# A change to a kernel

A Trainium2 kernel in raw Bass. Each change is traced through the code before it is run; then its result is given, and at the end why.

## The inputs

From the reference program:

~~~python
kernel_name = 'mk_decoder_postln_d1_seqx_r8_88a288'
~~~

The reference program's inputs, by name, type and shape:

~~~text
x: float32 [32, 64, 128]
ctx_1024: float32 [32, 64, 128]
mask_BxS2_fk1: float32 [32, 64]
L0_attn_W_aiv: float32 [128, 3072]
L0_attn_decay_bias: float32 [1024]
L0_attn_W_mix: float32 [1024, 128]
L0_attn_b_mix: float32 [128]
L0_xattn_Wp: float32 [128, 128]
L0_xattn_bp: float32 [128]
L0_ffn_routing_W: float32 [8, 128]
L0_ffn_expert_bias: float32 [8]
L0_ffn_sW1: float32 [128, 64]
L0_ffn_sb1: float32 [64]
L0_ffn_sW2: float32 [64, 128]
L0_ffn_sb2: float32 [128]
L0_ffn_rW1: float32 [8, 128, 64]
L0_ffn_rb1: float32 [8, 64]
L0_ffn_rW2: float32 [8, 64, 128]
L0_ffn_rb2: float32 [8, 128]
~~~

## The kernel

This version passes the check below. Parts that the changes do not touch are left out, as marked.

~~~python
import concourse.bass as bass
from concourse import mybir
from contextlib import ExitStack
def decoder_layer(nc, x, ctx_in, mask, w_aiv, decay_bias, w_mix, b_mix, wp, bp, routing_w,
                  expert_bias, s_w1, s_b1, s_w2, s_b2, r_w1, r_b1, r_w2, r_b2, out):
    F32, BF16, U32 = mybir.dt.float32, mybir.dt.bfloat16, mybir.dt.uint32
    ALU, ACT, AXX = mybir.AluOpType, mybir.ActivationFunctionType, mybir.AxisListType.X
    B, S, D = x.shape
    P = 128
    SEQ_T = P // S
    TILES = B * S // P
    TG = 4
    GROUPS = TILES // TG
    TOK = TG * P
    SEQ_G = TG * SEQ_T
    REC = w_mix.shape[0]
    CT = REC // P
    PAD = S + 1
    LEN = SEQ_G * PAD
    NH = 16
    DK = D // NH
    HH = NH // 2
    PAIRS = HH // 2
    UNITS = 2 * TG
    VC = DK + 1
    E, HID = r_b1.shape
    MT = E * HID // P
# ... lines 28 to 30 left out
    with ExitStack() as stack:
        def sb(name, shape, dt=F32):
            return stack.enter_context(nc.sbuf_tensor(name, shape, dt))
        def sem(name):
            return stack.enter_context(nc.semaphore(name))
        x_nat = sb("x_nat", [P, TILES, D])
        ctx_nat = sb("ctx_nat", [P, TILES, D])
        ctx_key = sb("ctx_key", [P, B, D])
# ... lines 39 to 47 left out
        NV = CT + MT + 1 + TILES
# ... lines 49 to 52 left out
        mask_key = sb("mask_key", [P, B])
# ... lines 54 to 56 left out
        bias_bc = sb("bias_bc", [P, 2 * D + E])
        ones_row = sb("ones_row", [1, P])
        ident = sb("ident", [P, P])
        kmask = sb("kmask", [P, HH])
        sel = sb("sel", [E + 1, MT, P])
        ind = sb("ind", [SEQ_T, P], BF16)
        iota_i = sb("iota_i", [P, TG * E], mybir.dt.int32)
        iota_f = sb("iota_f", [P, TG, E])
        restart = sb("restart", [P, LEN])
        xT = sb("xT", [P, TILES * P])
        cT = sb("cT", [P, TILES, P])
        a_buf = sb("a_buf", [P, CT, LEN])
        q_buf = sb("q_buf", [P, CT, LEN])
# ... lines 70 to 81 stand in the diff
        rden = sb("rden", [P, 2, NH])
        rdenm = sb("rdenm", [P, 2, NH])
# ... lines 84 to 90 stand in the diff
        top_i = sb("top_i", [P, TG, 8], U32)
        top_f = sb("top_f", [P, TG, 8])
        rt = [sb(f"rt{n}", [P, TG, E]) for n in range(12)]
        cf = sb("cf", [P, TG, E + 1])
        cfT = sb("cfT", [E + 1, TOK])
# ... lines 96 to 102 stand in the diff
        ZA, ZI, ZV, SC, TR, PV, CB, MX = bank
        x_in = [sem(f"x_in{g}") for g in range(GROUPS)]
        ctx_in_s = [sem(f"ctx_in{g}") for g in range(GROUPS)]
        key_in = sem("key_in")
        waiv_in = [sem(f"waiv_in{n}") for n in range(4)]
        small_in = sem("small_in")
        w_in = sem("w_in")
        out_done = sem("out_done")
# ... lines 111 to 115 left out
        prep_copied = sem("prep_copied")
        xb_made = sem("xb_made")
        za_ready, zi_ready, zv_ready = sem("za_ready"), sem("zi_ready"), sem("zv_ready")
        a_made, i_made, a2_made, s_made = sem("a_made"), sem("i_made"), sem("a2_made"), sem("s_made")
        a_clamped, iv_made, g_made = sem("a_clamped"), sem("iv_made"), sem("g_made")
        sig_made, u_made, h_made = sem("sig_made"), sem("u_made"), sem("h_made")
# ... lines 122 to 128 left out
        x1T_ready, x1T_made = sem("x1T_ready"), sem("x1T_made")
        kexp_made, v2_made = sem("kexp_made"), sem("v2_made")
        score_ready, max_made, shifted = sem("score_ready"), sem("max_made"), sem("shifted")
        exp_made, pT_ready, pT_made, pv_ready = sem("exp_made"), sem("pT_ready"), sem("pT_made"), sem("pv_ready")
# ... lines 133 to 135 left out
        x2T_ready, x2T_made = sem("x2T_ready"), sem("x2T_made")
        lg_ready, lg_made = sem("lg_ready"), sem("lg_made")
        top_made, topi_made, topf_made = sem("top_made"), sem("topi_made"), sem("topf_made")
        nabs_made, expl_made, ln1p_made = sem("nabs_made"), sem("expl_made"), sem("ln1p_made")
        route_step = sem("route_step")
        sp_made, act_made, cf_made = sem("sp_made"), sem("act_made"), sem("cf_made")
        cfT_ready, cfT_made = sem("cfT_ready"), sem("cfT_made")
# ... lines 143 to 148 left out
        PREP = ["vec", "mask", "x0", "wp", "rw", "bias"] + [f"x{g}" for g in range(1, GROUPS)] + \
               [f"c{g}" for g in range(GROUPS)]
        prep_at = lambda name: PREP.index(name) + 1
        prep_bank = lambda n: (SC, MX, TR, PV)[n % 4]
        PREP_BIAS, PREP_ALL = prep_at("bias"), len(PREP)
        PREP_X = [prep_at(f"x{g}") for g in range(GROUPS)]
        EARLY = prep_at("x0")
        SMALL = 12
# ... lines 157 to 163 stand in the diff
        tile = lambda ap, t: ap[:, t * P:(t + 1) * P]
        def head_start(engine, *sems):
            for s in sems:
                engine.sem_inc(s, 1)
        def groups(body, engine):
            body(0, None, None)
            body(1, 0, None)
            with engine.Fori(2, GROUPS) as i:
                body(i, i - 1, i - 2)
            body(None, GROUPS - 1, GROUPS - 2)
            body(None, None, GROUPS - 1)
        first = lambda g: isinstance(g, int) and g == 0
        block = stack.enter_context(nc.Block())
        @block.sync
        def _(sp):
            sp.sem_inc(out_done, 16)
# ... lines 180 to 207 left out
        def _(pool):
# ... lines 209 to 217 left out
            for half in range(2):
# ... lines 219 to 222 left out
                step(nc.gpsimd.affine_select(out=km, in_=km, compare_op=ALU.is_ge, fill=0.0, base=DK - 1,
                                             pattern=[[DK, HH]], channel_multiplier=-1))
            step(nc.gpsimd.memset(sel[:, :, :], 0.0))
            nc.gpsimd.affine_select(out=sel[:, :, :].rearrange("e m (b h) -> e m b h", b=2),
                                    in_=sel[:, :, :].rearrange("e m (b h) -> e m b h", b=2),
                                    compare_op=ALU.not_equal, fill=1.0, base=0,
                                    pattern=[[-2, MT], [-1, 2], [0, HID]], channel_multiplier=1).then_inc(const_made, 1)
            step(nc.gpsimd.memset(ind[:, :], 0.0))
            nc.gpsimd.affine_select(out=ind[:, :].rearrange("b (c q) -> b c q", c=SEQ_T),
                                    in_=ind[:, :].rearrange("b (c q) -> b c q", c=SEQ_T),
                                    compare_op=ALU.not_equal, fill=1.0, base=0,
                                    pattern=[[-1, SEQ_T], [0, S]], channel_multiplier=1).then_inc(const_made, 1)
            nc.gpsimd.iota(iota_i[:, :], pattern=[[0, TG], [1, E]], base=0, channel_multiplier=0).then_inc(const_made, 1)
            for n in range(TG):
# ... lines 237 to 269 stand in the diff
                name, to = PREP[n], prep_bank(n)
                if n >= 4:
                    pe.wait_ge(prep_copied, n - 3)
                if name == "vec":
                    pe.wait_ge(small_in, 16 * SMALL)
                    pe.wait_ge(dve_const, 1)
                    last = nc.tensor.transpose(to[:, 0:NV], vec_rows[:, :], ident[0:NV, 0:NV])
                elif name == "mask":
                    last = nc.tensor.transpose(to[:, 0:B], mask_rows[:, :, :].rearrange("b c s -> b (c s)"), ident[0:B, 0:B])
                elif name == "wp":
                    last = nc.tensor.transpose(to[:, 0:D], wp_nat[:, :], ident[:, :])
                elif name == "rw":
                    last = nc.tensor.transpose(to[:, 0:E], rw_nat[:, :], ident[0:E, 0:E])
                elif name == "bias":
                    pe.wait_ge(dve_const, 2)
                    last = nc.tensor.matmul(to[:, 0:2 * D + E], ones_row[:, :], row_bias[:, :], start=True, stop=True)
                else:
                    src, came = (x_nat, x_in) if name[0] == "x" else (ctx_nat, ctx_in_s)
                    g = int(name[1:])
                    pe.wait_ge(came[g], 16)
                    for t in range(TG):
                        last = nc.tensor.transpose(tile(to, t), src[:, g * TG + t, :], ident[:, :])
                last.then_inc(prep_tr, 1)
            def project(g, ct):
                if first(g):
                    pe.wait_ge(waiv_in[ct // 2], 16)
                for p, (z, ready) in enumerate(((ZA, za_ready), (ZI, zi_ready), (ZV, zv_ready))):
                    if not (first(g) and ct == 0):
                        pe.wait_ge((a_made, i_made, iv_made)[p], g * CT + ct)
                    nc.tensor.matmul(z[:, :], waiv_sb[:, p, ct * P:(ct + 1) * P], xT[:, bass.ds(g * TOK, TOK)],
                                     start=True, stop=True).then_inc(ready, 1)
            def mix(gA, gC, ct):
# ... lines 302 to 310 left out
                last = nc.tensor.matmul(CB[:, :], wmix_sb[:, ct, :], states, start=(ct == 0), stop=(ct == CT - 1))
                if ct == CT - 1:
                    last.then_inc(mix_ready, 1)
            def turn_mix(g):
                pe.wait_ge(mixT_made, g + 1)
                for t in range(TG):
                    last = nc.tensor.transpose(tile(CB, t), tile(mixT, t), ident[:, :])
                last.then_inc(mix_turned, 1)
            def scores(g, u):
                t, half = divmod(u, 2)
                if u == 0:
                    pe.wait_ge(x1T_made, g + 1)
                if half == 0:
                    pe.wait_ge(kexp_made, g * TG + t + 1)
                if u:
                    pe.wait_ge(shifted, g * UNITS + u)
                elif not first(g):
                    pe.wait_ge(res_made[2], g)
                pe.nop(nofuse=True)
                nc.tensor.matmul(SC[:, :], ind[:, :],
                                 key_bias[:, bass.ds(g * TG + t, 1), :].to_broadcast([SEQ_T, HH, S]),
                                 start=True, stop=False, skip_group_check=True)
                rows = slice(half * S, (half + 1) * S)
                for b in range(SEQ_T):
                    last = nc.tensor.matmul(SC[b * S:(b + 1) * S, :], x1T[rows, t * P + b * S:t * P + (b + 1) * S],
                                            kexp[t % 2][rows, :, b * S:(b + 1) * S],
                                            start=False, stop=True, skip_group_check=True)
                last.then_inc(score_ready, 1)
            def turn_probs(g, u):
# ... lines 340 to 346 stand in the diff
                pe.wait_ge(pT_made, g * UNITS + u + 1 + 1)
                if half == 0:
                    pe.wait_ge(v2_made, 2 * (g * TG + t + 1) + 1)
                    pe.wait_ge(attn_made, g * TG + t + 1)
                for p in range(PAIRS):
                    pair = half * PAIRS + p
                    for b in range(SEQ_T):
                        last = nc.tensor.matmul(PV[b * S:(b + 1) * S, pair * 2 * VC:(pair + 1) * 2 * VC],
                                                probT[u % 2][:, p * P + b * S:p * P + (b + 1) * S],
                                                v2[t][:, b, pair, :], start=True, stop=True)
                last.then_inc(pv_ready, 1)
            def turn(to, src):
                for t in range(TG):
                    last = nc.tensor.transpose(tile(to, t), src[:, t, :], ident[:, :])
# ... lines 361 to 365 left out
            def out_proj(g):
                pe.wait_ge(attnT_made, g + 1)
                pe.wait_ge(shifted, g * UNITS + UNITS)
                for t in range(TG):
                    nc.tensor.matmul(tile(SC, t), ones_row[:, :], row_bias[:, D:2 * D], start=True, stop=False)
                    last = nc.tensor.matmul(tile(SC, t), tile(attnT, t), wpT[:, :], start=False, stop=True)
                last.then_inc(wp_ready, 1)
            def turn_x2(g):
                pe.wait_ge(xn_made[2], g * TG + TG + 1)
                pe.wait_ge(res_made[3], g + 1)
                turn(MX, x2).then_inc(x2T_ready, 1)
            def logits(gB, g):
                pe.wait_ge(x2T_made, g + 1)
                if gB is not None:
                    pe.wait_ge(res_made[1], gB + 1)
                for t in range(TG):
                    last = nc.tensor.matmul(CB[:, t * E:(t + 1) * E], tile(x2T, t), rwT[:, :], start=True, stop=True)
                last.then_inc(lg_ready, 1)
            def hidden(g, m):
                width = P if m < MT else HID
                if m == 1:
                    pe.wait_ge(lg_made, g + 1)
                elif m >= 2:
                    pe.wait_ge(silu_made, g * (MT + 1) + m - 1 + 1)
                nc.tensor.matmul((MX, CB)[m % 2][0:width, :], w1_sb[:, m * P:m * P + width], x2T[:, :],
                                 start=True, stop=True).then_inc(hid_ready, 1)
            def turn_cf(g):
                pe.wait_ge(cf_made, g + 1)
                pe.wait_ge(silu_made, g * (MT + 1) + MT + 1)
                for t in range(TG):
                    last = nc.tensor.transpose(CB[0:E + 1, t * P:(t + 1) * P], cf[:, t, :], ident[:, :])
                last.then_inc(cfT_ready, 1)
            def spread_cf(g, m):
                if m == 0:
                    pe.wait_ge(cfT_made, g + 1)
                else:
                    pe.wait_ge(hw_made, g * MT + m + 1)
                nc.tensor.matmul(CB[:, :], sel[:, m, :], cfT[:, :], start=True, stop=True).then_inc(cb_ready, 1)
            def experts_out(g, parts):
                for part in parts:
# ... lines 406 to 409 left out
                    for t in range(TG):
                        if part == 0:
                            lhsT, rhs = tile(cfT, t), b2_sb[:, :]
                        elif part == 1:
                            lhsT, rhs = tile(hs[0:HID, MT, :], t), w2_sb[0:HID, MT, :]
                        else:
                            lhsT, rhs = tile(hw[:, part - 2, :], t), w2_sb[:, part - 2, :]
                        last = nc.tensor.matmul(tile(MX, t), lhsT, rhs, start=(part == 0 and t == 0),
                                                stop=(part == MT + 1), skip_group_check=True)
                    if part == MT + 1:
                        last.then_inc(y_ready, 1)
            def turn_x1(g):
                pe.wait_ge(xn_made[1], g * TG + TG + 1)
                if first(g):
                    pe.wait_ge(prep_copied, PREP_ALL)
                else:
                    pe.wait_ge(attnT_made, g)
# ... lines 427 to 498 stand in the diff
                mixes(6)
                if Bs:
                    out_proj(gB)
                mixes(7)
                if A:
                    turn_mix(gA)
            head_start(pe, score_ready, pT_ready, pv_ready, attnT_ready, x1T_ready)
# ... lines 506 to 509 left out
            pe.wait_ge(prep_copied, EARLY)
            groups(iteration, pe)
        @block.scalar
        def _(act):
# ... lines 514 to 529 left out
            def prep_copy(n):
                name, src = PREP[n], prep_bank(n)
                dst = {"vec": vec[:, :], "mask": mask_key[:, :], "wp": wpT[:, :], "rw": rwT[:, :], "bias": bias_bc[:, :]}.get(name)
                if dst is None:
                    g = int(name[1:])
                    dst = xT[:, g * TOK:(g + 1) * TOK] if name[0] == "x" else flat(cT[:, g * TG:(g + 1) * TG, :])
                act.wait_ge(prep_tr, n + 1)
                nc.scalar.activation(dst, src[:, 0:dst.shape[1]], ACT.Copy).then_inc(prep_copied, 1)
            def gates(g, ct):
                act.wait_ge(za_ready, g * CT + ct + 1)
                if not first(g):
                    act.wait_ge(h_made, (g - 1) * CT + ct + 1)
                nc.scalar.activation(seqs(a_buf, ct), toks(ZA[:, :]), ACT.Sigmoid, bias=vec[:, ct:ct + 1]).then_inc(a_made, 1)
                act.wait_ge(zi_ready, g * CT + ct + 1)
# ... lines 544 to 560 stand in the diff
                nc.scalar.activation(probT[u % 2][:, :], TR[:, :], ACT.Copy).then_inc(pT_made, 1)
            def deviation(n, g):
                act.wait_ge(mv_made[n], g * TG + TG)
                act.wait_ge(rstd_made[n], g + 1)
                nc.scalar.activation(norm_sb[n][2][:, :], norm_sb[n][1][:, :, 1], ACT.Sqrt,
                                     bias=eps_col[:, :]).then_inc(dev_made[n], 1)
            def iteration(gA, gB, gC):
                A, Bs, C = gA is not None, gB is not None, gC is not None
                if C:
# ... lines 570 to 623 stand in the diff
                    deviation(3, gC)
                if A:
                    act.wait_ge(mix_ready, gA + 1)
                    if Bs:
                        act.wait_ge(score_ready, (gB + 1) * UNITS + 1)
                    nc.scalar.activation(mixT[:, :], CB[:, :], ACT.Copy).then_inc(mixT_made, 1)
            def silu(g, m):
                width = P if m < MT else HID
                act.wait_ge(hid_ready, g * (MT + 1) + m + 1)
                nc.scalar.activation(hs[0:width, m, :], (MX, CB)[m % 2][0:width, :], ACT.Silu,
                                     bias=vec[0:width, R_B1 + m:R_B1 + m + 1]).then_inc(silu_made, 1)
            for n in range(EARLY):
                prep_copy(n)
            act.wait_ge(prep_copied, EARLY)
# ... lines 638 to 640 left out
        def _(dve):
# ... lines 642 to 658 left out
            def clamp_gate(g, ct):
                dve.wait_ge(a_made, g * CT + ct + 1)
                nc.vector.tensor_scalar(seqs(a_buf, ct), seqs(a_buf, ct), TINY, 1.0, ALU.max, ALU.min).then_inc(a_clamped, 1)
                dve.wait_ge(i_made, g * CT + ct + 1)
                dve.wait_ge(zv_ready, g * CT + ct + 1)
                nc.vector.tensor_tensor(iv_buf[:, ct, :], ZV[:, :], iv_buf[:, ct, :], ALU.mult).then_inc(iv_made, 1)
            def scan_decay(g, ct):
                dve.wait_ge(a_clamped, g * CT + ct + 1)
                if not first(g) and ct == 0:
                    dve.wait_ge(mix_ready, g)
                nc.vector.tensor_tensor_scan(h_buf[:, ct, :], a_buf[:, ct, :], restart[:, :], 0.0,
                                             ALU.mult, ALU.add).then_inc(g_made, 1)
            def scan_state(g, ct):
                at = g * CT + ct + 1
                dve.wait_ge(s_made, at)
                dve.wait_ge(iv_made, at)
                nc.vector.scalar_tensor_tensor(seqs(q_buf, ct), seqs(q_buf, ct), CLAMP, toks(iv_buf[:, ct, :]),
                                               ALU.max, ALU.mult).then_inc(sig_made, 1)
                dve.wait_ge(sig_made, at)
                dve.wait_ge(g_made, at)
                nc.vector.scalar_tensor_tensor(q_buf[:, ct, :], h_buf[:, ct, :], 1.0, q_buf[:, ct, :],
                                               ALU.min, ALU.mult).then_inc(u_made, 1)
                dve.wait_ge(u_made, at)
                nc.vector.tensor_tensor_scan(h_buf[:, ct, :], a_buf[:, ct, :], q_buf[:, ct, :], 0.0,
                                             ALU.mult, ALU.add).then_inc(h_made, 1)
            def shift(g, u):
                s3 = lambda a: a.rearrange("p (h k) -> p h k", k=S)
# ... lines 686 to 693 stand in the diff
                pv = PV[:, 0:NH * VC].rearrange("p (h c) -> p h c", c=VC)
                dve.wait_ge(pv_ready, g * UNITS + 2 * t + 2 + 1)
                nc.vector.reciprocal(rden[:, t % 2, :], pv[:, :, DK]).then_inc(rden_made, 1)
                dve.wait_ge(rden_made, g * TG + t + 1)
                dve.wait_ge(maskq_made, g + 1)
                nc.vector.tensor_scalar(rdenm[:, t % 2, :], rden[:, t % 2, :], mask_q[:, t:t + 1], None,
                                        ALU.mult).then_inc(rdenm_made, 1)
# ... lines 701 to 703 left out
                nc.vector.tensor_tensor(attn[:, t, :].rearrange("p (h c) -> p h c", c=DK), pv[:, :, 0:DK],
                                        rdenm[:, t % 2, :].unsqueeze(2).to_broadcast([P, NH, DK]),
                                        ALU.mult).then_inc(attn_made, 1)
# ... lines 707 to 716 left out
            def normalise(n, g, r, xn):
                st, mv, ln, rs = norm_sb[n]
                dve.wait_ge(dev_made[n], g + 2)
                nc.vector.reciprocal(rs[:, :], ln[:, :]).then_inc(rstd_made[n], 1)
                dve.wait_ge(rstd_made[n], g + 2)
                for t in range(TG):
                    nc.vector.tensor_scalar(xn[:, t, :], r[:, t, :], mv[:, t, 0:1], rs[:, t:t + 1],
# ... lines 724 to 739 stand in the diff
                last.then_inc(res_made[2], 1)
                stats(2, g, r2)
            def route_logits(g):
                dve.wait_ge(lg_ready, g + 1)
                nc.vector.tensor_tensor(lg[:, :, :], CB[:, 0:TG * E].rearrange("p (t e) -> p t e", e=E),
                                        bias_bc[:, None, 2 * D:].to_broadcast([P, TG, E]), ALU.add).then_inc(lg_made, 1)
                dve.wait_ge(lg_made, g + 1)
                nc.vector.scalar_tensor_tensor(rt[0][:, :, :], lg[:, :, :], -1.0, lg[:, :, :], ALU.mult, ALU.min).then_inc(nabs_made, 1)
# ... lines 748 to 756 left out
            def route_log(g):
# ... lines 758 to 773 left out
            def route_softplus(g):
                dve.wait_ge(ln1p_made, g + 1)
                dve.wait_ge(route_step, g * ROUTE + 5)
                nc.vector.tensor_tensor(rt[3][:, :, :], rt[3][:, :, :], rc[:, :, :], ALU.mult).then_inc(pick_step, 1)
                dve.wait_ge(pick_step, g * PICK + 4)
                nc.vector.tensor_tensor(rt[3][:, :, :], rt[3][:, :, :], rt[11][:, :, :], ALU.add).then_inc(pick_step, 1)
                dve.wait_ge(pick_step, g * PICK + 5)
                nc.vector.tensor_tensor(rt[3][:, :, :], rt[3][:, :, :], e[:, :, :], ALU.mult).then_inc(pick_step, 1)
                dve.wait_ge(pick_step, g * PICK + 6)
                nc.vector.scalar_tensor_tensor(rt[8][:, :, :], lg[:, :, :], 0.0, rt[3][:, :, :], ALU.max, ALU.add).then_inc(sp_made, 1)
            def route_combine(g):
                dve.wait_ge(act_made, g + 1)
                nc.vector.tensor_tensor(cf[:, :, 0:E], rt[9][:, :, :], rt[10][:, :, :], ALU.mult).then_inc(cf_made, 1)
            def weigh(g, m):
                dve.wait_ge(cb_ready, g * MT + m + 1)
                dve.wait_ge(silu_made, g * (MT + 1) + m + 1 + 1)
# ... lines 790 to 799 stand in the diff
                if C:
                    normalise(2, gC, r2, x2)
                if Bs:
# ... lines 803 to 853 stand in the diff
                    residual2(gB)
                if A:
                    residual1(gA)
                if C:
                    norm3(gC)
            groups(iteration, dve)
# ... lines 860 to 881 left out
~~~

## The check

Each version is built for the chip and then run in the instruction-level simulator with its race detector on. The run must end, and the outputs must be finite and agree with the reference within bounds. A version can fail by a data race, a semaphore race, a deadlock, NaN or inf, wrong values, a read of memory that it has not written, or a refusal by the build. The simulator fills memory that was never written with NaN and refuses most reads of bytes that still belong to an earlier tile.

## Change 1, to the kernel above

~~~diff
--- before.py
+++ after.py
@@ -70,12 +70,13 @@
         h_buf = sb("h_buf", [P, CT, LEN])
         iv_buf = sb("iv_buf", [P, CT, TOK])
         r1 = sb("r1", [P, TG, D])
-        x1 = sb("x1", [P, TG, D])
+        x1 = r1
         x1T = sb("x1T", [P, TOK])
         mixT = x1T
         kexp = [sb(f"kexp{n}", [P, HH, P]) for n in range(2)]
         v2 = [sb(f"v2{n}", [P, SEQ_T, HH, 2 * VC]) for n in range(TG)]
-        prob = [sb(f"prob{n}", [P, HH * S]) for n in range(2)]
+        PB = 4
+        prob = [sb(f"prob{n}", [P, HH * S]) for n in range(PB)]
         probT = [sb(f"probT{n}", [P, HH * S]) for n in range(2)]
         smax = sb("smax", [P, 2, HH])
         mask_q = sb("mask_q", [P, TG])
@@ -84,7 +85,7 @@
         attn = sb("attn", [P, TG, D])
         attnT = sb("attnT", [P, TOK])
         r2 = sb("r2", [P, TG, D])
-        x2 = sb("x2", [P, TG, D])
+        x2 = r2
         x2T = sb("x2T", [P, TOK])
         lg = sb("lg", [P, TG, E])
         top = sb("top", [P, TG, 8])
@@ -96,7 +97,7 @@
         hs = sb("hs", [P, MT + 1, TOK])
         hw = ctx_nat[:, :, :].rearrange("p (m t) d -> p m (t d)", m=MT)
         r3 = sb("r3", [P, TG, D])
-        y_out = sb("y_out", [P, TG, D])
+        y_out = r3
         norm_sb = {n: (sb(f"st{n}", [P, TG, 6]), sb(f"mv{n}", [P, TG, 2]),
                        sb(f"ln{n}", [P, TG]), sb(f"rstd{n}", [P, TG])) for n in (1, 2, 3)}
         bank = [stack.enter_context(nc.psum_tensor(f"bank{n}", [P, 512], F32)) for n in range(8)]
@@ -157,7 +158,6 @@
         DVE_CONSTS = 8
         ROUTE = 5
         PICK = 6
-        SQRT_AT = ((), (0, 1, 2, 3), (4, 5), (6, 7))
         seqs = lambda buf, ct: buf[:, ct, :].rearrange("p (s k) -> p s k", k=PAD)[:, :, 1:PAD]
         flat = lambda ap: ap.rearrange("p t d -> p (t d)")
         toks = lambda ap: ap.rearrange("p (s k) -> p s k", k=S)
@@ -237,33 +237,52 @@
                 step(nc.gpsimd.memset(v2[n][:, :, :, :], 0.0))
                 step(nc.gpsimd.memset(v2[n][0:S, :, :, DK:VC], 1.0))
                 step(nc.gpsimd.memset(v2[n][S:P, :, :, VC + DK:2 * VC], 1.0))
-            for g in range(GROUPS):
-                pool.wait_ge(prep_copied, PREP_BIAS)
-                pool.wait_ge(prep_copied, PREP_X[g])
-                xg = x_nat[:, g * TG:(g + 1) * TG, :]
-                nc.gpsimd.tensor_tensor(xg, xg, bias_bc[:, None, 0:D].to_broadcast([P, TG, D]),
-                                        ALU.add).then_inc(xb_made, 1)
-            pool.wait_ge(prep_copied, PREP_ALL)
-            pool.wait_ge(key_in, 32)
-            with pool.Fori(0, GROUPS) as g:
-                for t in range(TG):
-                    n = t % 2
-                    pool.wait_ge(score_ready, g * UNITS + max(0, 2 * (t - 1)) + 1)
-                    pool.wait_ge(v2_made, 2 * (g * TG + t) + 1)
-                    nc.gpsimd.tensor_tensor(kexp[n][:, :, :],
-                                            cT[:, bass.ds(g * TG + t, 1), :].to_broadcast([P, HH, P]),
-                                            kmask[:, :, None].to_broadcast([P, HH, P]), ALU.mult).then_inc(kexp_made, 1)
-                    pool.wait_ge(pv_ready, g * UNITS + 1)
-                    pool.wait_ge(kexp_made, g * TG + t + 1)
-                    for half in range(2):
-                        if half:
-                            pool.wait_ge(v2_made, 2 * (g * TG + t) + 1 + 1)
-                        rows = slice(half * S, (half + 1) * S)
-                        seq = bass.ds((g * TG + t) * SEQ_T, SEQ_T)
-                        src = ctx_key[rows, seq, :].rearrange("k b (n h d) -> k b n h d", h=2, d=DK)[:, :, :, half, :]
-                        nc.gpsimd.tensor_tensor(v2[t][rows, :, :, half * VC:half * VC + DK], src,
-                                                mask_key[rows, seq][:, :, None, None].to_broadcast([S, SEQ_T, HH, DK]),
-                                                ALU.mult).then_inc(v2_made, 1)
+            def square(g, ct):
+                pool.wait_ge(a_clamped, g * CT + ct + 1)
+                if not first(g):
+                    pool.wait_ge(h_made, (g - 1) * CT + ct + 1)
+                nc.gpsimd.tensor_tensor(seqs(q_buf, ct), seqs(a_buf, ct), seqs(a_buf, ct), ALU.mult).then_inc(a2_made, 1)
+            def keys(g, t):
+                if not (first(g) and t < 2):
+                    pool.wait_ge(score_ready, g * UNITS + 2 * (t - 1) + 1)
+                nc.gpsimd.tensor_tensor(kexp[t % 2][:, :, :],
+                                        cT[:, bass.ds(g * TG + t, 1), :].to_broadcast([P, HH, P]),
+                                        kmask[:, :, None].to_broadcast([P, HH, P]), ALU.mult).then_inc(kexp_made, 1)
+            def values2(g, t):
+                if not first(g):
+                    pool.wait_ge(pv_ready, (g - 1) * UNITS + 2 * t + 2 + 1)
+                pool.wait_ge(kexp_made, g * TG + t + 1)
+                for half in range(2):
+                    rows = slice(half * S, (half + 1) * S)
+                    seq = bass.ds((g * TG + t) * SEQ_T, SEQ_T)
+                    src = ctx_key[rows, seq, :].rearrange("k b (n h d) -> k b n h d", h=2, d=DK)[:, :, :, half, :]
+                    nc.gpsimd.tensor_tensor(v2[t][rows, :, :, half * VC:half * VC + DK], src,
+                                            mask_key[rows, seq][:, :, None, None].to_broadcast([S, SEQ_T, HH, DK]),
+                                            ALU.mult).then_inc(v2_made, 1)
+                    pool.wait_ge(v2_made, 2 * (g * TG + t) + half + 1 + 1)
+            def iteration(gA, gB, gC):
+                A, Bs = gA is not None, gB is not None
+                for q in range(TG):
+                    if A:
+                        square(gA, 2 * q)
+                        square(gA, 2 * q + 1)
+                    if Bs and q < 2:
+                        keys(gB, q + 2)
+                        values2(gB, q + 2)
+                if first(gA):
+                    for g in range(GROUPS):
+                        pool.wait_ge(prep_copied, PREP_BIAS)
+                        pool.wait_ge(prep_copied, PREP_X[g])
+                        xg = x_nat[:, g * TG:(g + 1) * TG, :]
+                        nc.gpsimd.tensor_tensor(xg, xg, bias_bc[:, None, 0:D].to_broadcast([P, TG, D]),
+                                                ALU.add).then_inc(xb_made, 1)
+                    pool.wait_ge(prep_copied, PREP_ALL)
+                    pool.wait_ge(key_in, 32)
+                if A:
+                    for t in range(2):
+                        keys(gA, t)
+                        values2(gA, t)
+            groups(iteration, pool)
         @block.tensor
         def _(pe):
             def prep(n):
@@ -340,7 +359,7 @@
                 pe.wait_ge(exp_made, g * UNITS + u + 1)
                 pe.wait_ge(pT_made, g * UNITS + u + 1)
                 for p in range(PAIRS):
-                    last = nc.tensor.transpose(tile(TR, p), tile(prob[u % 2], p), ident[:, :])
+                    last = nc.tensor.transpose(tile(TR, p), tile(prob[u % PB], p), ident[:, :])
                 last.then_inc(pT_ready, 1)
             def values(g, u):
                 t, half = divmod(u, 2)
@@ -427,72 +446,100 @@
                 turn(TR, x1).then_inc(x1T_ready, 1)
             def iteration(gA, gB, gC):
                 A, Bs, C = gA is not None, gB is not None, gC is not None
-                for q in range(TG):
-                    if A:
-                        project(gA, 2 * q)
-                    if q == 0:
-                        if C:
-                            turn_x2(gC)
-                        if Bs:
-                            turn_x1(gB)
-                    if q and Bs:
-                        scores(gB, 2 * q)
-                        turn_probs(gB, 2 * q - 2)
-                    if C and q == 1:
-                        hidden(gC, 0)
-                        hidden(gC, 1)
-                    if C and q == 2:
-                        turn_cf(gC)
-                    if C and q == 3:
-                        spread_cf(gC, 2)
-                        experts_out(gC, (2,))
-                    if A:
-                        project(gA, 2 * q + 1)
-                    if q == 0:
-                        if Bs:
-                            scores(gB, 0)
-                        if C:
-                            logits(gB, gC)
-                    if Bs:
-                        scores(gB, 2 * q + 1)
-                    if q and Bs:
-                        turn_probs(gB, 2 * q - 1)
-                        values(gB, 2 * q - 2)
-                    if C and q == 1:
-                        hidden(gC, 2)
-                    if C and q == 2:
-                        spread_cf(gC, 0)
-                        experts_out(gC, (0,))
-                    if C and q == 3:
-                        spread_cf(gC, 3)
-                    if q and Bs:
-                        values(gB, 2 * q - 1)
-                    if C and q == 1:
-                        hidden(gC, 3)
-                        hidden(gC, 4)
-                    if C and q == 2:
-                        spread_cf(gC, 1)
-                        experts_out(gC, (1,))
-                    if C and q == 3:
-                        experts_out(gC, (3, 4))
+                if A:
+                    project(gA, 0)
+                if C:
+                    turn_x2(gC)
+                if Bs:
+                    turn_x1(gB)
+                if A:
+                    project(gA, 1)
+                if Bs:
+                    scores(gB, 0)
+                if C:
+                    logits(gB, gC)
+                if A:
+                    project(gA, 2)
+                if Bs:
+                    scores(gB, 1)
+                if A:
+                    project(gA, 3)
+                if Bs:
+                    scores(gB, 2)
+                if C:
+                    hidden(gC, 0)
+                    hidden(gC, 1)
+                if Bs:
+                    scores(gB, 3)
+                if A:
+                    project(gA, 4)
+                if Bs:
+                    turn_probs(gB, 0)
+                    scores(gB, 4)
+                    turn_probs(gB, 1)
+                    values(gB, 0)
+                if A:
+                    project(gA, 5)
+                if Bs:
+                    values(gB, 1)
+                    turn_probs(gB, 2)
+                    scores(gB, 5)
+                if A:
+                    project(gA, 6)
+                if Bs:
+                    turn_probs(gB, 3)
+                    values(gB, 2)
+                    scores(gB, 6)
+                if C:
+                    hidden(gC, 2)
+                if Bs:
+                    values(gB, 3)
+                if C:
+                    hidden(gC, 3)
+                    hidden(gC, 4)
+                    turn_cf(gC)
+                if A:
+                    project(gA, 7)
+                if C:
+                    spread_cf(gC, 0)
+                if Bs:
+                    scores(gB, 7)
+                if C:
+                    experts_out(gC, (0,))
+                    spread_cf(gC, 1)
+                    experts_out(gC, (1,))
+                    spread_cf(gC, 2)
+                    experts_out(gC, (2,))
                 if first(gA):
                     for n in range(EARLY, len(PREP)):
                         prep(n)
                     pe.wait_ge(w_in, 16 * 6)
                     pe.wait_ge(const_made, 3)
                     pe.wait_ge(kb_made, 2)
+                if Bs:
+                    turn_probs(gB, 4)
+                if C:
+                    spread_cf(gC, 3)
+                    experts_out(gC, (3,))
+                if Bs:
+                    turn_probs(gB, 5)
+                    values(gB, 4)
                 mixes = lambda *cts: [mix(gA, gC, ct) for ct in cts if A]
-                if Bs:
-                    turn_probs(gB, UNITS - 2)
                 mixes(0, 1)
                 if Bs:
-                    turn_probs(gB, UNITS - 1)
-                    values(gB, UNITS - 2)
+                    turn_probs(gB, 6)
+                    values(gB, 5)
+                if C:
+                    experts_out(gC, (4,))
+                mixes(2)
+                if Bs:
+                    turn_probs(gB, 7)
+                    values(gB, 6)
                 if C:
                     experts_out(gC, (5,))
-                mixes(2, 3)
-                if Bs:
-                    values(gB, UNITS - 1)
+                mixes(3)
+                if Bs:
+                    values(gB, 7)
                 mixes(4, 5)
                 if Bs:
                     turn_attn(gB)
@@ -544,17 +591,12 @@
                 if not first(g):
                     act.wait_ge(sig_made, (g - 1) * CT + ct + 1)
                 nc.scalar.activation(iv_buf[:, ct, :], ZI[:, :], ACT.Sigmoid).then_inc(i_made, 1)
-            def square(g, ct):
-                act.wait_ge(a_clamped, g * CT + ct + 1)
-                if not first(g):
-                    act.wait_ge(h_made, (g - 1) * CT + ct + 1)
-                nc.scalar.activation(seqs(q_buf, ct), seqs(a_buf, ct), ACT.Square).then_inc(a2_made, 1)
             def gate_sqrt(g, ct):
                 act.wait_ge(a2_made, g * CT + ct + 1)
                 nc.scalar.activation(seqs(q_buf, ct), seqs(q_buf, ct), ACT.Sqrt, bias=1.0, scale=-1.0).then_inc(s_made, 1)
             def exps(g, u):
                 act.wait_ge(shifted, g * UNITS + u + 1)
-                nc.scalar.activation(prob[u % 2][:, :], prob[u % 2][:, :], ACT.Exp).then_inc(exp_made, 1)
+                nc.scalar.activation(prob[u % PB][:, :], prob[u % PB][:, :], ACT.Exp).then_inc(exp_made, 1)
             def probs_turned(g, u):
                 act.wait_ge(pT_ready, g * UNITS + u + 1 + 1)
                 act.wait_ge(pv_ready, g * UNITS + max(0, u - 1) + 1)
@@ -570,54 +612,65 @@
                     deviation(2, gC)
                 if Bs:
                     deviation(1, gB)
-                for q in range(TG):
+                if A:
+                    gates(gA, 0)
+                if C:
+                    act.wait_ge(x2T_ready, gC + 1)
+                    nc.scalar.activation(x2T[:, :], MX[:, :], ACT.Copy).then_inc(x2T_made, 1)
+                if Bs:
+                    act.wait_ge(x1T_ready, gB + 2)
+                    nc.scalar.activation(x1T[:, :], TR[:, :], ACT.Copy).then_inc(x1T_made, 1)
+                if A:
+                    for ct in (1, 2, 3):
+                        gates(gA, ct)
+                if Bs or C:
+                    nc.scalar.preload_act_table_set("natural_log_exp_and_others")
+                if C:
+                    act.wait_ge(nabs_made, gC + 1)
+                    nc.scalar.activation(rt[1][:, :, :], rt[0][:, :, :], ACT.Exp).then_inc(expl_made, 1)
+                if Bs:
+                    for u in range(4):
+                        exps(gB, u)
+                if C:
+                    act.wait_ge(route_step, gC * ROUTE + 1)
+                    nc.scalar.activation(rt[3][:, :, :], rt[2][:, :, :], ACT.Ln).then_inc(ln1p_made, 1)
+                for n in range(2):
+                    if Bs:
+                        probs_turned(gB, n)
                     if A:
-                        gates(gA, 2 * q)
-                    if Bs and q:
-                        probs_turned(gB, 2 * q - 2)
-                    if q == 0:
-                        if C:
-                            act.wait_ge(x2T_ready, gC + 1)
-                            nc.scalar.activation(x2T[:, :], MX[:, :], ACT.Copy).then_inc(x2T_made, 1)
-                        if Bs:
-                            act.wait_ge(x1T_ready, gB + 2)
-                            nc.scalar.activation(x1T[:, :], TR[:, :], ACT.Copy).then_inc(x1T_made, 1)
-                    if C and q == 2:
-                        act.wait_ge(cfT_ready, gC + 1)
-                        nc.scalar.activation(cfT[:, :], CB[0:E + 1, :], ACT.Copy).then_inc(cfT_made, 1)
+                        gate_sqrt(gA, 2 * n)
+                        gate_sqrt(gA, 2 * n + 1)
+                if C:
+                    act.wait_ge(sp_made, gC + 1)
+                    nc.scalar.activation(rt[9][:, :, :], rt[8][:, :, :], ACT.Sqrt).then_inc(act_made, 1)
+                for n in range(2):
                     if A:
-                        gates(gA, 2 * q + 1)
-                    if Bs and q:
-                        probs_turned(gB, 2 * q - 1)
-                    if C and q == 1:
-                        for m in range(MT + 1):
-                            silu(gC, m)
-                    if Bs or (C and q == 1):
-                        nc.scalar.preload_act_table_set("natural_log_exp_and_others")
+                        gates(gA, 4 + n)
                     if Bs:
-                        exps(gB, 2 * q)
-                    if C and q == 1:
-                        act.wait_ge(nabs_made, gC + 1)
-                        nc.scalar.activation(rt[1][:, :, :], rt[0][:, :, :], ACT.Exp).then_inc(expl_made, 1)
+                        probs_turned(gB, 2 + n)
+                if C:
+                    for m in range(MT + 1):
+                        silu(gC, m)
+                if A:
+                    gates(gA, 6)
+                if C:
+                    act.wait_ge(cfT_ready, gC + 1)
+                    nc.scalar.activation(cfT[:, :], CB[0:E + 1, :], ACT.Copy).then_inc(cfT_made, 1)
+                if A:
+                    gates(gA, 7)
+                if Bs:
+                    nc.scalar.preload_act_table_set("natural_log_exp_and_others")
+                    for u in range(4, 8):
+                        exps(gB, u)
+                for n in range(4):
                     if Bs:
-                        exps(gB, 2 * q + 1)
-                    if C and q == 1:
-                        act.wait_ge(route_step, gC * ROUTE + 1)
-                        nc.scalar.activation(rt[3][:, :, :], rt[2][:, :, :], ACT.Ln).then_inc(ln1p_made, 1)
+                        probs_turned(gB, 4 + n)
                     if A:
-                        square(gA, 2 * q)
-                        square(gA, 2 * q + 1)
-                        for ct in SQRT_AT[q]:
-                            gate_sqrt(gA, ct)
-                    if C and q == 1:
-                        act.wait_ge(sp_made, gC + 1)
-                        nc.scalar.activation(rt[9][:, :, :], rt[8][:, :, :], ACT.Sqrt).then_inc(act_made, 1)
+                        gate_sqrt(gA, 4 + n)
                 if first(gA):
                     for n in range(EARLY, len(PREP)):
                         prep_copy(n)
                 if Bs:
-                    probs_turned(gB, UNITS - 2)
-                    probs_turned(gB, UNITS - 1)
                     act.wait_ge(attnT_ready, gB + 2)
                     nc.scalar.activation(attnT[:, :], TR[:, :], ACT.Copy).then_inc(attnT_made, 1)
                 if C:
@@ -686,8 +739,8 @@
                 dve.wait_ge(score_ready, g * UNITS + u + 1 + 1)
                 nc.vector.tensor_reduce(smax[:, u % 2, :], s3(SC[:, :]), AXX, ALU.max).then_inc(max_made, 1)
                 dve.wait_ge(max_made, g * UNITS + u + 1)
-                dve.wait_ge(pT_ready, g * UNITS + max(0, u - 1) + 1)
-                nc.vector.tensor_tensor(s3(prob[u % 2][:, :]), s3(SC[:, :]),
+                dve.wait_ge(pT_ready, g * UNITS + max(0, u - PB + 1) + 1)
+                nc.vector.tensor_tensor(s3(prob[u % PB][:, :]), s3(SC[:, :]),
                                         smax[:, u % 2, :].unsqueeze(2).to_broadcast([P, HH, S]),
                                         ALU.subtract).then_inc(shifted, 1)
             def attend(g, t):
@@ -724,16 +777,18 @@
                                             ALU.subtract, ALU.mult).then_inc(xn_made[n], 1)
             def residual1(g):
                 dve.wait_ge(mix_turned, g + 1)
+                dve.wait_ge(x1T_ready, g + 1)
                 dve.wait_ge(xb_made, g + 1)
                 nc.vector.tensor_tensor(flat(r1[:, :, :]), CB[:, :],
                                         x_nat[:, bass.ds(g * TG, TG), :].rearrange("p t d -> p (t d)"),
                                         ALU.add).then_inc(res_made[1], 1)
                 stats(1, g, r1)
             def norm1(g):
-                dve.wait_ge(x1T_ready, g + 1)
                 normalise(1, g, r1, x1)
             def residual2(g):
                 dve.wait_ge(wp_ready, g + 1)
+                if not first(g):
+                    dve.wait_ge(x2T_ready, g)
                 for t in range(TG):
                     last = nc.vector.scalar_tensor_tensor(r2[:, t, :], tile(SC, t), mask_q[:, t:t + 1], x1[:, t, :],
                                                           ALU.mult, ALU.add)
@@ -790,10 +845,10 @@
                 nc.vector.tensor_tensor(hw[:, m, :], CB[:, :], hs[:, m, :], ALU.mult).then_inc(hw_made, 1)
             def residual3(g):
                 dve.wait_ge(y_ready, g + 1)
+                dve.wait_ge(out_done, 16 * g + 16)
                 nc.vector.tensor_tensor(flat(r3[:, :, :]), MX[:, :], flat(x2[:, :, :]), ALU.add).then_inc(res_made[3], 1)
                 stats(3, g, r3)
             def norm3(g):
-                dve.wait_ge(out_done, 16 * g + 16)
                 normalise(3, g, r3, y_out)
             def iteration(gA, gB, gC):
                 A, Bs, C = gA is not None, gB is not None, gC is not None
@@ -803,51 +858,46 @@
                     norm1(gB)
                     dve.wait_ge(prep_copied, PREP_ALL)
                     nc.vector.tensor_copy(mask_q[:, :], vec[:, bass.ds(R_MASK + gB * TG, TG)]).then_inc(maskq_made, 1)
-                for q in range(TG):
-                    for n in (2 * q, 2 * q + 1):
-                        if A:
-                            clamp_gate(gA, n)
-                        if C and n == 4:
-                            route_combine(gC)
+                for n in range(CT):
+                    if A:
+                        clamp_gate(gA, n)
+                    if C and n == 1:
+                        route_logits(gC)
+                    if C and n == 3:
+                        route_log(gC)
+                    if C and n == 5:
+                        route_combine(gC)
+                    if Bs and n == 6:
+                        attend(gB, 0)
+                    if Bs:
+                        shift(gB, n)
+                    if A:
+                        scan_decay(gA, n)
+                    if C and n == 3:
+                        route_softplus(gC)
+                    if n == 7:
+                        if C:
+                            weigh(gC, 0)
                         if Bs:
-                            if n % 2 == 0 and q >= 2:
-                                attend(gB, q - 2)
-                            if q:
-                                shift(gB, n)
-                        if C and n == 7:
-                            weigh(gC, 2)
-                    if q == 0:
-                        if Bs:
-                            shift(gB, 0)
-                            shift(gB, 1)
+                            attend(gB, 1)
                         if C:
-                            route_logits(gC)
-                    if C and q == 1:
-                        route_log(gC)
-                    if A:
-                        scan_decay(gA, 2 * q)
-                        scan_decay(gA, 2 * q + 1)
-                    if C and q == 1:
-                        route_softplus(gC)
-                    if C and q == 2:
-                        weigh(gC, 0)
-                    if A and q >= 2:
-                        for ct in SQRT_AT[q - 1][:2]:
-                            scan_state(gA, ct)
-                    if C and q == 2:
-                        weigh(gC, 1)
-                    if C and q == 3:
-                        weigh(gC, 3)
-                    if A and q >= 2:
-                        for ct in SQRT_AT[q - 1][2:]:
-                            scan_state(gA, ct)
+                            weigh(gC, 1)
+                    if A and n >= 4:
+                        scan_state(gA, n - 4)
+                if C:
+                    weigh(gC, 2)
+                    weigh(gC, 3)
+                if A:
+                    scan_state(gA, 4)
+                    scan_state(gA, 5)
                 if Bs:
                     attend(gB, 2)
                 if A:
                     scan_state(gA, 6)
+                if Bs:
+                    attend(gB, 3)
+                if A:
                     scan_state(gA, 7)
-                if Bs:
-                    attend(gB, 3)
                 if C:
                     residual3(gC)
                 if Bs:
~~~

### Trace

1. The diff in order:
 - x1, x2 and y_out become aliases of r1, r2 and r3; prob grows from 2 to PB = 4 buffers.
 - SQRT_AT goes.
 - Pool: its two straight loops become `iteration`, with `square` (a_clamped, h_made, a2_made), `keys` (kexp) and `values2` (v2).
 - PE: turn_probs reads prob[u % PB]; the iteration order is rewritten (ZA, ZI, ZV, SC, TR, PV, CB, MX).
 - ACT: square removed, exps uses PB, order rewritten.
 - DVE: shift waits on pT_ready with PB; residual1 gains x1T_ready; residual2 gains x2T_ready; residual3 gains out_done; norm1 and norm3 lose their waits; order rewritten.

2. Can r1 be overwritten while PE still reads x1? residual1(g) waits `x1T_ready, g + 1`. PE gives x1T_ready a head start of 1, so g turns have finished, groups 0..g-1. For gA = 2 that covers turn_x1(1). residual2(gB) reads x1 earlier on DVE and increments res_made[2]. The norm itself is elementwise in place, after dev_made, which follows mv_made. Closed.

3. r2 as x2: residual2(g) waits `x2T_ready, g`. That semaphore has no head start (ACT waits gC + 1), so turns 0..g-1 are done. residual3(gC) reads x2 earlier in the DVE order and its res_made[3] increment precedes residual2. r3 as y_out: residual3(g) waits out_done 16g + 16, with 16 given by `sp.sem_inc(out_done, 16)`, so g stores have landed. Closed by those waits.

4. prob with four buffers: shift(g,u) waits pT_ready ≥ 8g + max(0,u-3) + 1. With the head start, for u = 4 one transpose of this group is done, which is the reader of prob[0]; for u = 7, transposes 0..3. For u = 0, all of the previous group. Space: two more 2 KiB prob buffers against three removed tiles, so it shrinks.

5. Pool square: `nc.gpsimd.tensor_tensor` on SBUF fp32 is legal and touches no PSUM. a_clamped orders the a_buf read, h_made of the previous group orders the q_buf overwrite, and ACT's gate_sqrt waits a2_made. keys(g,2) waits score_ready 8g + 3, so scores 0 and 1 are done and kexp[0] is free. values2(g,t) waits pv_ready 8(g-1) + 2t + 3, so both readers of v2[t] are done. Closed.

6. Sizes for the order simulation: PE calls hidden 0..4 and experts parts 0..5, so MT = 4. `hw = ctx_nat...rearrange("p (m t) d -> p m (t d)", m=MT)` takes the product of a TOK-wide (512) row of CB and hs, giving TILES = 16 at D = 128 and GROUPS = 4. So `Fori(2, GROUPS)` runs bodies with gA, gB and gC all present, first (2, 1, 0).

7. First trips: iteration(0, None, None): PE projects 0..7 against ACT gates 0..3, gate_sqrt 0..3, gates 4..7; Pool squares follow DVE clamps. Nothing waits backwards. PE preps come after project 7, ACT copies after gate_sqrt 7, Pool's prep waits after its squares. iteration(1, 0, None): there are no silus, so ACT passes from probs_turned(3) straight to gates 6 and 7.

8. Iteration (2, 1, 0), start. PE: project 0, turn_x2, turn_x1, project 1, scores 0, logits, project 2, scores 1, project 3, scores 2, hidden 0, hidden 1, scores 3, project 4. DVE: clamp 0, shift 0, decay 0, clamp 1, route_logits, and so on to route_softplus after shift 3. ACT exps 0..3 need shifts 0..3, then Ln. Scores n always precedes the project that needs the clamp after shift n, so all of this progresses. Part of route_log is left out; route_softplus holds the printed ln1p wait.

9. Middle. PE turn_probs 0, scores 4 (Pool keys(1,2) is reached after squares 0 and 1), turn_probs 1, values 0, project 5, values 1, turn_probs 2, scores 5, project 6, turn_probs 3. ACT reaches PT0, sqrt 0, 1, PT1, sqrt 2, 3, rt Sqrt, gates 4, PT2, gates 5, PT3. DVE reaches clamp 4, shift 4, clamp 5, route_combine, shift 5. project 6 needs a_made 2·8+6 and iv_made 2·8+6, both met by gates 5 and clamp 5.

10. Next on PE is values(1, 2). divmod(2,2) = (1,0), so half is 0 and it waits `attn_made, g * TG + t + 1` = 6. Is attend(1,0) required for that? values(0,0) waits attn_made ≥ 1 before any attend is possible, since attend(0,0) waits pv_ready 3. The passing version therefore has a start of 1. attend increments once per tile: group 0 gives 4, plus 1 makes 5. So 6 needs attend(1,0). The lines giving the start value are left out, but attend reads the whole of PV that values(2) overwrites, so this count is the protecting one.

11. Where is attend(1,0) on DVE? `if Bs and n == 6: attend(gB, 0)`, after `clamp_gate(gA, n)` with n = 6. That clamp waits a_made 2·8+7 = 23, the increment of gates(2, 6).

12. Where is gates(2, 6) on ACT? After `for m in range(MT + 1): silu(gC, m)`. silu(0, 2) waits hid_ready 3; hidden 0 and 1 have given 2. The third comes from hidden(0, 2), which PE issues after `values(gB, 2)` and `scores(gB, 6)`. Even a spare increment would stop silu 3.

13. The ring closes: PE values 2 waits for DVE attend 0; DVE is held at clamp 6 waiting for ACT gates 6; ACT is held at silu 2 waiting for PE hidden 2, which sits behind values 2. The passing order put attend(0) at n = 4, with hidden 2..4 at q = 1 before values(2), so this ring was absent.

14. Remaining orders: Pool is not in the ring; its squares 6 and 7 merely starve. mix and experts waits, partly left out, lie later than the stop.

15. Aliases, prob buffers and Pool squares close by their waits. The ring in steps 10–13 depends only on queue order, so it is met on every schedule at the first body holding A, B and C, before any output of group 0. The forecast is a hang.

Verdict before the run: it deadlocks (chance of passing: 4 in 100).

### Result

The version deadlocked.

~~~text
DeadlockException: Deadlock detected!
simulate(): machine quiescent with 39 timeline(s) still parked — deadlock:
  core 0 I-1153: parked on SemWait { wait: SyncWait { sync_type: semaphore, id: 170, ant_name: Some("attn_made"), wait_mode: sem_ge_reg, wait_value: None, wait_reg: Some("PE_tmp_1025") }, receive_overhead_ns: 29 }
  core 0 I-2069: parked on SemWait { wait: SyncWait { sync_type: semaphore, id: 192, ant_name: Some("hid_ready"), wait_mode: sem_ge_reg, wait_value: None, wait_reg: Some("Activation_tmp_2066") }, receive_overhead_ns: 8 }
  core 0 I-2889: parked on SemWait { wait: SyncWait { sync_type: semaphore, id: 126, ant_name: Some("a_made"), wait_mode: sem_ge_reg, wait_value: None, wait_reg: Some("DVE_tmp_2886") }, receive_overhead_ns: 7 }
[cut]
~~~

## Trying a fix

Steps 10–13 found this ring: `attn_made` is PE in `values(1, 2)`, `hid_ready` is ACT in `silu(0, 2)`, and `a_made` is DVE in `clamp_gate(2, 6)`. The remaining timelines are cut. A repair must run `attend(gB, 0)` before that clamp, leaving the new PE and ACT orders intact.

~~~diff
--- before.py
+++ after.py
@@ -860,4 +860,6 @@
                     nc.vector.tensor_copy(mask_q[:, :], vec[:, bass.ds(R_MASK + gB * TG, TG)]).then_inc(maskq_made, 1)
                 for n in range(CT):
+                    if Bs and n == 6:
+                        attend(gB, 0)
                     if A:
                         clamp_gate(gA, n)
@@ -868,6 +870,4 @@
                     if C and n == 5:
                         route_combine(gC)
-                    if Bs and n == 6:
-                        attend(gB, 0)
                     if Bs:
                         shift(gB, n)
~~~

`attend(gB, 0)` needs only values 0 and 1, which PE reaches with gates 4 and clamp 4. Values 2 then releases hidden 2 to 4, the silus and gates 6. `attend(gB, 1)` needs project 7, scores 7 and `spread_cf` 0, all ahead of values 4; attend 2 and 3 also follow their producers. Counts and space are unchanged. The left-out waits of `mix` and `experts_out`, or a race the hang hid, remain the risk, so a pass is likely but not certain. Chance of passing: 77 in 100.

The patched version passed the check.

The run confirms that the build, the race detector and the values accept the new place of `attend(gB, 0)`; the patched version was not run on a chip. The patch cures the ring but gives up clamp 6 running ahead of attend 0. Moving hidden 2 to 4 between `turn_probs(gB, 3)` and `values(gB, 2)` is another place, untested. The forecast's "needs only values 0 and 1" is too narrow: attend also has `dve.wait_ge(maskq_made, g + 1)`, whose increment stands earlier in the same DVE body, and lines 701 to 703 of attend are left out.

## Why change 1 failed

Each queue stops at its first unmet wait, so an increment placed behind that wait cannot arrive before the wait is met. In the printed orders three such waits, on PE, DVE and ACT, each need an increment that stands behind the next. Before the change, attend 0 stood at n = 4, and hidden 2 to 4 at q = 1 came ahead of values 2, so neither the DVE link nor the PE link of this ring existed. The semaphore waits are in the program, so a chip would likely hang too (not run there).

The trace in hindsight. The forecast was right, and by the real cause: steps 10 to 13 hold and decided it. Step 10 inferred the `attn_made` start of 1 from the wait of values(0, 0), because the lines giving it are left out; the parked wait names `attn_made` but keeps its value in a register, so the message fits that count without showing it. Step 8 left part of route_log unseen, and step 14 left the mix and experts waits. The pass of the patched version settles that those, the aliases of steps 2 and 3, the four prob buffers and the Pool squares hold in the simulator.

To carry over. When work is re-interleaved across several in-order queues, take each wait in one queue to the instruction that increments it, list everything ahead of that instruction in its own queue, and follow the waits in that list in the same way. Do this for each kind of loop body, and above all for the first one where all pipeline stages are present.
